# A change to a kernel

A Trainium2 kernel in raw Bass. Each change is traced through the code before it is run; then its result is given, and at the end why.

## The inputs

From the reference program:

~~~python
kernel_name = 'mk_gps_d1_gnn_r8_5b1157'
~~~

The reference program's inputs, by name, type and shape:

~~~text
x: float32 [1250, 768]
src: int32 [40000]
dst: int32 [40000]
edge_type_3: int32 [40000]
L0_gnn_W1: float32 [3, 768, 768]
L0_gnn_q1: float32 [768, 4]
L0_gnn_k1: float32 [768, 4]
L0_gnn_b1: float32 [768]
L0_gnn_W2: float32 [3, 768, 768]
L0_gnn_q2: float32 [768, 1]
L0_gnn_k2: float32 [768, 1]
L0_gnn_b2: float32 [768]
L0_mix_W_qkv: float32 [768, 2304]
L0_mix_b_qkv: float32 [2304]
L0_mix_W_out: float32 [768, 768]
L0_mix_b_out: float32 [768]
L0_ffn_weight_t: int8 [768, 768]
L0_ffn_bias: float32 [768]
~~~

## The kernel

This version passes the check below. Parts that the changes do not touch are left out, as marked.

~~~python
from contextlib import ExitStack
import concourse.bass as bass
from concourse import mybir
F32 = mybir.dt.float32
F16 = mybir.dt.float16
BF16 = mybir.dt.bfloat16
I32 = mybir.dt.int32
I8 = mybir.dt.int8
U16 = mybir.dt.uint16
ALU = mybir.AluOpType
ACT = mybir.ActivationFunctionType
AX = mybir.AxisListType
ds = bass.ds
P = 128
N = 1250
D = 768
E = 40000
R = 3
H = 4
HD = D // H
K6 = D // P
NB = -(-N // P)
NPAD = NB * P
TAIL = N - (NB - 1) * P
WD = 42
WK = WD * R
NW = -(-N // WD)
ND = NW * WD
DB = 3 * WD
NDB = ND // DB
DTAIL = N - (NDB - 1) * DB
ET = 125
NT = E // ET
NP = NT // 2
# ... lines 35 to 41 stand in the diff
GW = 2 * DB
NG = ND // GW
M2_0 = 1
KEEP = 12800
WT_TILES = 2 * R * K6
# ... lines 47 to 49 left out
def build(nc, x, src, dst, et, W1, q1, k1, b1, W2, q2, k2, b2, Wqkv, bqkv, Wo, bo, wf, bf, W1t, W2t, out):
    ctx = ExitStack()
    with ctx:
        def sem(name):
            return ctx.enter_context(nc.semaphore(name))
# ... lines 55 to 63 left out
        def place(name, shape, dt, offset):
            return nc.alloc_sbuf_tensor_at(name, shape, dt, offset=base + KEEP + -(-offset // 32) * 32)
        ident = keep("ident", [P, P], F32, 4)
# ... lines 67 to 71 left out
        kcol_leak = keep("kcol_leak", [P, NB, R * H], F32, 4)
# ... lines 73 to 90 left out
        xt_hi = place("xt_hi", [P, K6, NPAD], F16, 0)
        xt_lo = place("xt_lo", [P, K6, NPAD], F16, 15360)
# ... lines 93 to 95 left out
        X = place("X", [P, NB, D], F32, 67584)
        KF = place("KF", [P, NB, D], F32, 98304)
        V = place("V", [P, NB, K6, P + 1], F32, 129024)
        QF = place("QF", [P, K6, NPAD], F32, 159984)
        xn = [place(f"xn{j}", [P, D], F32, 159984 + 3072 * j) for j in range(2)]
        ev_t = [place(f"ev_t{j}", [P, CW], F32, 166400 + 1536 * j) for j in range(2)]
        ev_m = [place(f"ev_m{j}", [P, CW], F32, 169600 + 1536 * j) for j in range(2)]
        yt_hi = place("yt_hi", [P, K6, NPAD], F16, 98304)
        yt_lo = place("yt_lo", [P, K6, NPAD], F16, 98304 + 15360)
# ... lines 105 to 115 left out
        ao = [place(f"ao{j}", [P, CW], F32, 145408 + 1536 * j) for j in range(2)]
        bk_bc = place("bk_bc", [P, 2 * D], F32, 190704)
        bsum = place("bsum", [P, D], F32, 196848)
# ... lines 119 to 125 stand in the diff
        oh_s = place("oh_s", [P, OHS, ND], F16, 70656)
        oh_k = place("oh_k", [P, OHS, P], F16, 80736)
        c_row = place("c_row", [P, ND], F32, 81760)
# ... lines 129 to 146 left out
        mr = place("mr", [32, H, WK], F32, 107328)
        al = place("al", [32, R, H, WD], F32, 109344)
        al2 = place("al2", [32, R, H, WD], F32, 111360)
# ... lines 150 to 166 stand in the diff
        p2 = [place(f"p2_{j}", [P, GW], F32, 115712 + 1024 * j) for j in range(2)]
        ph2 = [place(f"ph2_{j}", [P, GW + 4], F16, 117760 + 512 * j) for j in range(2)]
        pl2 = [place(f"pl2_{j}", [P, GW + 4], F16, 118784 + 512 * j) for j in range(2)]
# ... lines 170 to 191 left out
        ps = ctx.enter_context(nc.psum_tensor("ps", [P, 8, 512], F32))
# ... lines 193 to 204 left out
        h_d = scratch("h_d", (ND, D), F32)
        y_d = scratch("y_d", (ND, D), F32)
        def sub(t, i):
            v = t[:, ds(i, 1)]
            if len(v.shape) == 2:
                return v
            names = "abcd"[:len(v.shape) - 2]
            return v.rearrange(f"p o {' '.join(names)} -> p (o {names[0]}) {' '.join(names[1:])}")
# ... lines 213 to 220 left out
        tr_done = sem("tr_done")
        th_done = sem("th_done")
        tl_done = sem("tl_done")
        w_in = [sem(f"w_in{j}") for j in range(2)]
        w_hi_done = sem("w_hi_done")
        w_lo_done = sem("w_lo_done")
        g_done = sem("g_done")
# ... lines 228 to 279 left out
        t_step = sem("t_step")
        tq_st = sem("tq_st")
        xrh_in = [sem(f"xrh_in{j}") for j in range(2)]
# ... lines 283 to 288 stand in the diff
        phi_done = sem("phi_done")
        plo_done = sem("plo_done")
        mm_done = sem("mm_done")
        he_done = sem("he_done")
        hz_step = sem("hz_step")
        hm_step = sem("hm_step")
        hx_step = sem("hx_step")
        hf_done = sem("hf_done")
        h_st = sem("h_st")
        hn_in = [sem(f"hn_in{j}") for j in range(2)]
# ... lines 299 to 344 left out
        def window(eng, w, with_tile0=True):
            tile0 = eng.value_load(tabrow[0:1, ds(4 * w, 1)], min_val=0, max_val=NP - 2) if with_tile0 else None
            count = eng.value_load(tabrow[0:1, ds(4 * w + 1, 1)], min_val=2, max_val=NP)
            first = eng.value_load(tabrow[0:1, ds(4 * w + 2, 1)], min_val=0, max_val=NW * NP)
# ... lines 349 to 351 left out
        def store_xr(sp, m, i, j):
            r, h0 = m // 2, m % 2 * 2
            sp.dma_start(xr_d[h0:h0 + 2, r, ds(i, 1), :, :].rearrange("h o p n -> p (o h) n"),
                         ev[j][:, :, :, :].rearrange("p h s n -> p h (s n)")).then_inc(ev_out[j], 16)
        CH2 = [W2[r, :, c * CW:(c + 1) * CW].rearrange("(k p) n -> p k n", p=P) for r in range(R) for c in range(2)]
        C_Q, C_O, C_X = 4, 6, 8
        C_2 = C_X + 2 * R
        def weights_load(sp, m):
            sp.wait_ge(w_hi_done, C_X + m - 1)
            sp.wait_ge(w_lo_done, C_X + m - 1)
            sp.dma_start(wst[m % 2][:, :, :], CH[C_X + m]).then_inc(w_in[m % 2], 16)
        def load_head(sp, g):
# ... lines 364 to 371 stand in the diff
                         ev2[j][:, :, :]).then_inc(ev_out[j], 16)
        def load_q2(sp, g):
            sp.dma_start(qb2[g % 2][:, :, :, :].rearrange("p s r d -> p (s r) d"),
                         tq2_d[:, :, g * GW:(g + 1) * GW].rearrange("s r d -> (s r) d").unsqueeze(0).to_broadcast([P, 2 * R, GW])
# ... lines 376 to 380 left out
        def store_out(sp, b):
            rows = DB if b < NDB - 1 else DTAIL
# ... lines 383 to 386 left out
        def _(sp):
            for a, arr in enumerate((src, dst, et)):
# ... lines 389 to 461 left out
            with sp.Fori(PW, PW + NB // 2) as v:
# ... lines 463 to 469 left out
            sp.dma_start(b1_bc[:, :], b1.unsqueeze(0).to_broadcast([P, D])).then_inc(b1_in, 16)
            for h in range(H):
                if h >= 2:
                    sp.wait_ge(mm_done, (h - 1) * R * NB + 2)
                loads = ((1,), (), (2,), (3,))[h]
# ... lines 475 to 497 stand in the diff
            for r in range(R):
                sp.dma_start(kbc2[r:WK:R, :], kq2_d[R + r, 0:ND].unsqueeze(0).to_broadcast([WD, ND])).then_inc(k2_in, 16)
            sp.dma_start(qr2[0:NW, :, :], kq2_d[0:R, 0:ND].rearrange("a (w d) -> w a d", d=WD)).then_inc(q2_in, 16)
            def weights_load2(m):
                sp.wait_ge(w_hi_done, C_2 + m - 1)
                sp.wait_ge(w_lo_done, C_2 + m - 1)
                sp.dma_start(wst[m % 2][:, :, :], CH2[m]).then_inc(w_in[m % 2], 16)
            for m in range(2 * R):
                if 2 <= m + 2 < 2 * R:
                    weights_load2(m + 2)
                with sp.Fori(0, NB // 2) as ii:
                    if M2_0 <= m < M2_0 + 3:
                        for jw in range(2):
                            w = 2 * (NB // 2 * (m - M2_0) + ii) + jw
                            sp.wait_ge(mk2_step, 2 * w + 1)
                            sp.dma_start(mb2[jw][0:WK, :], mb_d[ds(w, 1), :, :].rearrange("o p n -> (o p) n")).then_inc(mb_in[jw], 16)
# ... lines 514 to 556 left out
        def _(pool):
# ... lines 558 to 599 left out
            with pool.Fori(0, NB) as i:
                pool.tensor_tensor(sub(X, i), sub(X, i), bsum[:, :], ALU.add).then_inc(xb_done, 1)
# ... lines 602 to 604 left out
            for n in range(K6 * NRG):
                g, p6 = n // K6, n % K6
                pool.wait_ge(y_hi, n + 1)
                pool.tensor_tensor(yt_lo[:, p6, g * RG:(g + 1) * RG], yv[n % 2][:, :], yt_hi[:, p6, g * RG:(g + 1) * RG],
                                   ALU.subtract).then_inc(y_lo, 1)
# ... lines 610 to 615 left out
            pool.wait_ge(b1_in, 16)
            for j in range(2):
                pool.memset(xrh[j][:, :, :, 2 * HD:2 * HD + 1].rearrange("p r b o -> p (r b) o"), 1.0)
# ... lines 619 to 631 stand in the diff
                        for j in range(2):
                            n = (h * R + r) * NB + 2 * ss + j
                            pool.wait_ge(phi_done, n + 1)
                            pool.wait_ge(mm_done, n + 1)
                            pool.tensor_tensor(pl[j][:, 0:ND], pf[j][:, :], ph[j][:, 0:ND], ALU.subtract).then_inc(plo_done, 1)
# ... lines 637 to 646 stand in the diff
            pool.memset(x2[0][:, :, 2 * D:2 * D + 1], 1.0)
            for j in range(2):
                pool.memset(ph2[j][:, GW:GW + 4], 0.0)
# ... lines 650 to 653 left out
            for g in range(NG):
                for r in range(R):
                    with pool.Fori(0, NB // 2) as ss:
                        for j in range(2):
                            n = H * R * NB + (g * R + r) * NB + 2 * ss + j
                            pool.wait_ge(phi_done, n + 1)
                            pool.wait_ge(mm_done, n + 1)
                            pool.tensor_tensor(pl2[j][:, 0:GW], p2[j][:, :], ph2[j][:, 0:GW], ALU.subtract).then_inc(plo_done, 1)
            def add_x(b):
                pool.wait_ge(f_out, 2 * b + 2)
                pool.tensor_tensor(fo[b % 2][0:DB, :], fo[b % 2][0:DB, :], fx[b % 2][0:DB, :], ALU.add).then_inc(fo_done, 1)
# ... lines 665 to 670 left out
        def _(act):
            def w_hi_part(c):
                act.wait_ge(w_in[c % 2], 16 * (c // 2 + 1))
                if c >= 2:
                    weights_free(act, c - 2)
                act.activation(w_hi[c % 2][:, :, :], wst[c % 2][:, :, :], ACT.Copy).then_inc(w_hi_done, 1)
# ... lines 677 to 741 left out
            for p0, p1, chunk in w1_segments():
                with act.Fori(p0, p1) as wi:
                    for jw in range(2):
# ... lines 745 to 753 left out
                        for g in range(3):
                            act.wait_ge(ct_tr, 3 * w + g + 4)
                            if g < 2:
                                act.activation(CT[:, 4 * g:4 * g + 4, :, ds(w * WD, WD)],
                                               ps[:, 3 + g, 0:4 * WK].rearrange("p (i d r) -> p i r d", i=4, r=R), ACT.Copy).then_inc(ct_done, 1)
                            else:
                                rows = ND - (NB - 1) * P
                                act.activation(CT[:, 8, :, ds(w * WD, WD)], ps[:, 5, 0:WK].rearrange("p (d r) -> p r d", r=R), ACT.Copy)
                                act.activation(CT[0:rows, 9, :, ds(w * WD, WD)],
                                               ps[0:rows, 5, WK:2 * WK].rearrange("p (d r) -> p r d", r=R), ACT.Copy).then_inc(ct_done, 1)
                for m in range(split, splittable(p1)):
                    w_hi_part(C_X + m)
                split = splittable(p1)
            with act.Fori(PW, PW + NB // 2) as v:
# ... lines 768 to 812 stand in the diff
                        n = (2 * R + m) * NB + 2 * ii + j
                        act.wait_ge(ev_out[j], 16 * ((2 * R + m) * NB // 2 + ii) + 16)
                        act.wait_ge(g_done, 6 * NB + n + 1)
                        act.activation(ev2[j][:, 1, :], ps[:, 6 + j, 0:CW], ACT.Copy).then_inc(xr_hi, 1)
                if m + 2 < 2 * R:
                    w_hi_part(C_2 + m + 2)
            for g in range(NG):
                for r in range(R):
# ... lines 821 to 827 stand in the diff
                            act.wait_ge(mm_done, n + j + 1)
                            act.activation(ph2[j][:, 0:GW], p2[j][:, :], ACT.Copy).then_inc(phi_done, 1)
            act.wait_ge(wf_in, 32)
            act.activation(wf16[:, :, :], wf8[:, :, :].bitcast(I8), ACT.Copy).then_inc(wf_done, 1)
            for b in range(NDB):
                act.wait_ge(f_tr, b + 1)
                act.activation(fqt[b % 2][:, :, 0:DB], ps16[:, b % 2, 0:K6 * DB].rearrange("p (k n) -> p k n", k=K6), ACT.Copy).then_inc(f_cp, 1)
        @block.vector
        def _(dve):
            dve.sem_inc(tl_done, 4)
# ... lines 838 to 852 left out
            for c, rows in enumerate((P, P, rest)):
                for m, op in enumerate((ALU.min, ALU.max)):
                    last = dve.tensor_reduce(tmm[0:rows, c, m:m + 1], e_key[0:rows, c, :], AX.X, op)
# ... lines 856 to 858 left out
            for c, rows in enumerate((P, P, rest)):
                for m in range(2):
                    last = dve.tensor_scalar(tbc[0:rows, c, m, :], ones[0:rows, 0:32], tmm[0:rows, c, m:m + 1], None, ALU.mult)
# ... lines 862 to 940 left out
            for p6 in range(K6):
                o = p6 % 3 * (P + 1)
                for hf in range(2):
                    h0, h1 = 64 * hf, 64 * hf + 64
                    dve.tensor_copy(kvd[h0:h1, p6, h0:h1], ps[h0:h1, 4 + p6 // 3, o + h0:o + h1])
                    last = dve.tensor_copy(zm[h0:h1, p6, 2 * p6 + hf:2 * p6 + hf + 1], ps[h0:h1, 4 + p6 // 3, o + P:o + P + 1])
# ... lines 947 to 1017 left out
            for p0, p1, chunk in w1_segments():
                with dve.Fori(p0, p1) as wi:
                    tile0, count, first = window(dve, 2 * wi)
                    for jw in range(2):
                        w = 2 * wi + jw
                        with dve.Fori(0, count) as jj:
# ... lines 1024 to 1026 left out
                            for u in range(2):
                                dve.tensor_scalar(oh_s[0:ET, ds(slot + u, 1), :].rearrange("p o n -> p (o n)"), iota_s[0:ET, :],
                                                  srcT[0:ET, ds(t + u, 1)], None, ALU.is_equal)
                                last = dve.tensor_scalar(oh_k[0:ET, ds(slot + u, 1), 0:WK].rearrange("p o n -> p (o n)"), iota_k[0:ET, :],
# ... lines 1031 to 1048 left out
            def softmax_tables(t0, nh, tr_count, q_sem, q_count, mr, qr, al, al2, mx, mx2, tq):
# ... lines 1050 to 1065 left out
                dve.scalar_tensor_tensor(mx[0:NW, :, :], mx2[0:NW, :, :], 1e-2 * BIG, mx2[0:NW, :, :], ALU.is_gt, ALU.mult).then_inc(t_step, 1)
                dve.wait_ge(t_step, t0 + 8)
                tv = tq[0:NW, :, :, :].rearrange("p s (r h) d -> p s r h d", r=R)
                for r in range(R):
                    dve.tensor_tensor(tv[:, 0, r, :, :], qv[:, r, :, :], mx[0:NW, :, :], ALU.subtract).then_inc(t_step, 1)
                    dve.scalar_tensor_tensor(tv[:, 1, r, :, :], qv[:, r, :, :], 0.2, mx[0:NW, :, :], ALU.mult, ALU.subtract).then_inc(t_step, 1)
# ... lines 1072 to 1074 left out
            with dve.Fori(PW + 1, PW + NB // 2) as v:
                for j in range(2):
                    xr_lo_part(2 * v + j, j)
            dve.sem_inc(p_done, 2)
# ... lines 1079 to 1093 stand in the diff
                    a = r * H + h
                    dve.wait_ge(qb_in[i % 2], 16 * (i // 2 + 1))
                    with dve.Fori(0, NB // 2) as ss:
                        n = i * NB + 2 * ss
# ... lines 1098 to 1105 stand in the diff
                            dve.wait_ge(x_done, n + j + 1)
                            dve.wait_ge(plo_done, n + j + 1)
                            dve.scalar_tensor_tensor(pf[j][:, :], vb[j][:, :], 2.0, CT[:, ds(2 * ss + j, 1), r, :].rearrange("p o n -> p (o n)"),
                                                     ALU.min, ALU.mult).then_inc(p_done, 1)
                    if h >= 1 and r == 0:
                        head_z(h - 1)
# ... lines 1112 to 1126 stand in the diff
            for m in range(2 * R):
                if m == M2_0:
                    dve.wait_ge(k2_in, 48)
                with dve.Fori(0, NB // 2) as ii:
                    for j in range(2):
                        dve.wait_ge(xr_hi, (2 * R + m) * NB + 2 * ii + j + 1)
                        dve.tensor_tensor(ev2[j][:, 0, :], ps[:, 6 + j, 0:CW], ev2[j][:, 1, :], ALU.subtract).then_inc(g_free, 1)
                    if M2_0 <= m < M2_0 + 3:
                        for jw in range(2):
# ... lines 1136 to 1139 left out
                            dve.tensor_tensor_reduce(out=tt_junk2[jw][0:WK, :], in0=mb2[jw][0:WK, :], in1=kbc2[0:WK, :], scale=1.0, scalar=2 * BIG,
                                                     op0=ALU.add, op1=ALU.max, accum_out=mk2[jw][0:WK, :]).then_inc(mk2_step, 1)
                            dve.wait_ge(mk2_step, 2 * w + 5)
                            dve.tensor_copy(mkt[0:WK, 0, ds(w, 1)], mk2[jw][0:WK, :]).then_inc(mk2_step, 1)
                if m == 2 * R - 2:
                    softmax_tables(14, 1, 2, q2_in, 16, mr2, qr2, al_2, al2_2, mx_2, mx2_2, tq2)
            def group_out(g):
                dve.wait_ge(mm_done, H * R * NB + (g + 1) * R * NB + 2)
                for b in range(2):
# ... lines 1149 to 1153 left out
                    dve.tensor_scalar(oz[b][0:DB, 0:1], ps[0:DB, bank + 1, CW:CW + 1], 1e-30, None, ALU.max).then_inc(o_step, 1)
                    dve.wait_ge(o_step, k + 1)
                    dve.reciprocal(oz[b][0:DB, 1:2], oz[b][0:DB, 0:1]).then_inc(o_step, 1)
                    dve.wait_ge(o_step, k + 2)
                    for hf in range(2):
                        dve.scalar_tensor_tensor(ot[b][0:DB, hf * CW:(hf + 1) * CW], ps[0:DB, bank + hf, 0:CW], oz[b][0:DB, 1:2],
                                                 ac[b][0:DB, hf * CW:(hf + 1) * CW], ALU.mult, ALU.add).then_inc(o_step, 1)
            for g in range(NG):
                dve.wait_ge(q2b_in[g % 2], 16 * (g // 2 + 1))
                for r in range(R):
                    with dve.Fori(0, NB // 2) as ss:
                        n = H * R * NB + (g * R + r) * NB + 2 * ss
                        for j in range(2):
# ... lines 1167 to 1173 stand in the diff
                            dve.wait_ge(x_done, n + j + 1)
                            dve.wait_ge(plo_done, n + j + 1)
                            dve.scalar_tensor_tensor(p2[j][:, :], v2[j][:, :], 2.0,
                                                     CT[:, ds(2 * ss + j, 1), r, g * GW:(g + 1) * GW].rearrange("p o n -> p (o n)"),
                                                     ALU.min, ALU.mult).then_inc(p_done, 1)
# ... lines 1179 to 1181 left out
            def block_out(b):
# ... lines 1183 to 1186 left out
                for hf in range(2):
                    dve.scalar_tensor_tensor(fo[j][0:DB, hf * CW:(hf + 1) * CW], ps[0:DB, 2 + 2 * j + hf, 0:CW], 0.02 * 0.01,
                                             bf_bc[0:DB, hf * CW:(hf + 1) * CW], ALU.mult, ALU.add).then_inc(f_out, 1)
            for b in range(NDB):
# ... lines 1191 to 1207 left out
        def _(pe):
            pe.wait_ge(consts_done, 4)
            pe.wait_ge(e_step, 4)
            for c, rows in enumerate((P, P, NT - 2 * P)):
# ... lines 1212 to 1214 left out
                for m in range(2):
                    last = pe.transpose(ps[0:32, 6 + m, o], tbc[0:rows, c, m, :], ident[0:rows, 0:rows])
# ... lines 1217 to 1220 left out
            with pe.Fori(0, NB // 2) as ii:
                for j in range(2):
                    i = 2 * ii + j
                    pe.wait_ge(ln_done, i + 1)
                    for hf in range(2):
                        pe.wait_ge(tl_done, 2 * i + hf + 1)
                        for k in range(3):
                            last = pe.transpose(ps[:, 2 * j + hf, k * P:(k + 1) * P], xn[j][:, (3 * hf + k) * P:(3 * hf + k + 1) * P], ident[:, :])
                        last.then_inc(tr_done, 1)
            def product(c, t_hi, t_lo, i, bank):
                hi, lo = w_hi[c % 2], w_lo[c % 2]
                for k in range(K6):
# ... lines 1233 to 1235 left out
                    last = pe.matmul(ps[:, bank, 0:CW], a_lo, hi[:, k, :], start=False, stop=(k == K6 - 1))
# ... lines 1237 to 1247 left out
            for p6 in range(K6):
                o = p6 % 3 * (P + 1)
                for b in range(NB):
                    rows = P if b < NB - 1 else TAIL
                    last = pe.matmul(ps[:, 4 + p6 // 3, o:o + P + 1], KF[0:rows, b, p6 * P:(p6 + 1) * P], V[0:rows, b, p6, :],
# ... lines 1253 to 1255 left out
            def wq_tile(t):
                r, nb = t // K6 % R, t % K6
                pe.wait_ge(wt_in[t % 3], 16 * (t // 3 + 1))
                for k in range(K6):
# ... lines 1260 to 1265 left out
                    last = pe.matmul(o, wt[t % 3][:, k * P:(k + 1) * P], q, start=(t % (WT_TILES // 2) == 0 and k == 0), stop=(nb == K6 - 1),
                                     skip_group_check=True)
                last.then_inc(wt_used, 1)
            for c in range(2):
                cc = C_Q + c
                pe.wait_ge(w_lo_done, cc + 1)
                for fb in range(3):
                    for k in range(K6):
                        w_h, w_l = w_hi[cc % 2][:, k, fb * P:(fb + 1) * P], w_lo[cc % 2][:, k, fb * P:(fb + 1) * P]
                        for step, (w, t) in enumerate(((w_h, xt_hi), (w_h, xt_lo), (w_l, xt_hi))):
                            for g in range(NRG):
# ... lines 1277 to 1279 left out
                                last = pe.matmul(ps[:, g, 0:RG], w, t[:, k, g * RG:(g + 1) * RG], start=(k == 0 and step == 0),
# ... lines 1281 to 1291 left out
            for g in range(NRG):
                for p6 in range(K6):
                    last = pe.matmul(ps[0:2 * K6, g, 0:RG], zm[:, p6, :], QF[:, p6, g * RG:(g + 1) * RG], start=(p6 == 0), stop=(p6 == K6 - 1))
# ... lines 1295 to 1307 left out
            def node_columns(hi, lo, n):
                for i in range(NB):
                    o = ps[:, 4, i * n:(i + 1) * n]
                    for k in range(K6):
# ... lines 1312 to 1314 left out
                        last = pe.matmul(o, a_lo, hi[:, k, :], start=False, stop=(k == K6 - 1), skip_group_check=True)
                last.then_inc(kc_done, 1)
            def node_rows(hi, lo, n):
                for g in range(NRG):
                    for k in range(K6):
                        for step, (w, t) in enumerate(((hi, xt_hi), (hi, xt_lo), (lo, xt_hi))):
                            last = pe.matmul(ps[0:n, g, 0:RG], w[:, k, :], t[:, k, g * RG:(g + 1) * RG], start=(k == 0 and step == 0),
# ... lines 1322 to 1336 left out
            def count_window(w, count, first):
                def tile(jj, start, stop):
                    pe.wait_ge(oh_rdy, first + jj + 1)
                    for u in range(2):
                        slot = (first + jj) % (OHS // 2) * 2 + u
                        for q in range(3):
                            last = pe.matmul(ps[:, q, 0:ND // 3], oh_k[0:ET, ds(slot, 1), :].rearrange("p o n -> p (o n)"),
# ... lines 1344 to 1351 left out
            for p0, p1, chunk in w1_segments():
# ... lines 1353 to 1355 left out
                with pe.Fori(p0, p1) as wi:
                    _, count, first = window(pe, 2 * wi, False)
                    for jw in range(2):
# ... lines 1359 to 1367 left out
                        for g in range(3):
                            pe.wait_ge(ct_done, 3 * w + g + 1)
                            for i in range(4 * g, min(4 * g + 4, NB)):
                                n = min(P, ND - i * P)
                                last = pe.transpose(ps[0:n, 3 + g, (i - 4 * g) * WK:(i - 4 * g + 1) * WK], c_row[0:WK, i * P:i * P + n], ident[0:WK, 0:WK])
# ... lines 1373 to 1381 left out
            for h in range(H):
                last = pe.transpose(ps[0:NW, 0, h * WK:(h + 1) * WK], mkt[0:WK, h, :], ident[0:WK, 0:WK])
            last.then_inc(t_tr, 1)
            last_products(PW + 1, PW + NB // 2)
            pe.wait_ge(one_done, 2)
            def unit_products(h, r, s, j, first, last_unit):
                rows = xrh[h % 2][:, r, :, :]
                lo = rows[:, ds(s, 1), 0:HD].rearrange("p o n -> p (o n)")
                hi = rows[:, ds(s, 1), HD:2 * HD + 1].rearrange("p o n -> p (o n)")
                for b in range(NDB):
                    o = b % 2 * (HD + 1)
                    out_hi, out_lo = ps[:, b // 2, o:o + HD + 1], ps[:, b // 2, o:o + HD]
                    p_hi, p_lo = ph[j][:, b * DB:b * DB + P], pl[j][:, b * DB:b * DB + P]
                    pe.matmul(out_hi, p_hi, hi, start=(first and b % 2 == 0), stop=False, skip_group_check=True)
                    pe.matmul(out_lo, p_hi, lo, start=False, stop=False, skip_group_check=True)
                    mm = pe.matmul(out_hi, p_lo, hi, start=False, stop=last_unit, skip_group_check=True)
                mm.then_inc(mm_done, 1)
# ... lines 1399 to 1405 stand in the diff
                        unit_products(h, r, s, s, s == 0, False)
                    with pe.Fori(1 if r == 0 else 0, NB // 2) as ss:
# ... lines 1408 to 1426 stand in the diff
                cc = C_2 + m
                pe.wait_ge(w_lo_done, cc + 1)
                with pe.Fori(0, NB // 2) as ii:
                    for j in range(2):
                        pe.wait_ge(g_free, 12 * NB + m * NB + 2 * ii + j + 1)
                        product(cc, xt_hi, xt_lo, 2 * ii + j, 6 + j).then_inc(g_done, 1)
                if m == 2 * R - 2:
                    pe.wait_ge(mk2_step, 2 * NW + 4)
                    pe.wait_ge(kr_out, 2 * NRG)
                    pe.transpose(ps[0:NW, 0, 0:WK], mkt[0:WK, 0, :], ident[0:WK, 0:WK]).then_inc(t_tr, 1)
            pe.wait_ge(one_done, 4)
            pe.wait_ge(t_step, 16)
            def unit_products2(g, r, s, j, first):
                rows = x2[r]
                def cols(a, b):
                    return rows[:, ds(s, 1), a:b].rearrange("p o n -> p (o n)")
# ... lines 1443 to 1480 left out
            for b in range(NDB):
# ... lines 1482 to 1484 left out
                for k in range(K6):
                    last = pe.transpose(ps16[:, b % 2, k * DB:(k + 1) * DB], fq[b % 2][0:DB, k * P:(k + 1) * P], ident16[0:DB, 0:DB])
# ... lines 1487 to 1515 left out
~~~

## The check

Each version is built for the chip and then run in the instruction-level simulator with its race detector on. The run must end, and the outputs must be finite and agree with the reference within bounds. A version can fail by a data race, a semaphore race, a deadlock, NaN or inf, wrong values, a read of memory that it has not written, or a refusal by the build. The simulator fills memory that was never written with NaN and refuses most reads of bytes that still belong to an earlier tile.

## Change 1, to the kernel above

~~~diff
--- before.py
+++ after.py
@@ -35,7 +35,8 @@
 CW = 384
 XH = 2 * HD + 2
 XR2 = 2 * D + 2
-V2_0 = 2 * H * R * NB
+V2_0 = 3 * H * R * NB // 2
+PARTS = ((0, 6), (6, NDB))
 NRG = 4
 RG = NPAD // NRG
 BIG = -1e30
@@ -119,7 +120,7 @@
         b2_bc0 = place("b2_bc0", [P, D], F32, 173056)
         ev = [place(f"ev{j}", [P, 2, 2, HD], F16, 67584 + 1536 * j) for j in range(2)]
         ev2 = [place(f"ev2_{j}", [P, 2, CW], F16, 67584 + 1536 * j) for j in range(2)]
-        hn = [place(f"hn{j}", [P, D], F32, 70784 + 3072 * j) for j in range(2)]
+        hn = [place(f"hn{j}", [P, NDB, CW], F32, 72288 + 15360 * j) for j in range(2)]
         kq2 = place("kq2", [2 * R, NPAD], F32, 82944)
         CT = place("CT", [P, NB, R, ND], U16, 124160)
         assert 124160 + NB * R * ND * 2 <= 202600
@@ -150,17 +151,17 @@
         mx = place("mx", [32, H, WD], F32, 113376)
         mx2 = place("mx2", [32, H, WD], F32, 114048)
         tq = place("tq", [32, 2, R * H, WD], F32, 114720)
-        xrh = [place(f"xrh{j}", [P, R, NB, XH], F16, (72064, 0)[j]) for j in range(2)]
-        qbc = [place(f"qbc{j}", [P, 2, ND], F32, 95232 + 10080 * j) for j in range(2)]
+        xrh = [place(f"xrh{j}", [P, R, NB, XH], F16, (72288, 0)[j]) for j in range(2)]
+        qbc = [place(f"qbc{j}", [P, 2, ND], F32, 95456 + 10080 * j) for j in range(2)]
         vb = [place(f"vb{j}", [P, ND], F32, 23168 + 5056 * j) for j in range(2)]
         pf = [place(f"pf{j}", [P, ND], F32, 33280 + 5056 * j) for j in range(2)]
         ph = [place(f"ph{j}", [P, ND + 4], F16, 43392 + 2528 * j) for j in range(2)]
         pl = [place(f"pl{j}", [P, ND + 4], F16, 48448 + 2528 * j) for j in range(2)]
-        he = place("he", [P, NDB, HD + 1], F32, 53504)
-        he_z = place("he_z", [P, NDB, 1], F32, 123072)
-        he_m = place("he_m", [P, NDB, HD], F32, 61312)
-        he_e = place("he_e", [P, NDB, HD], F32, 115392)
-        b1_bc = place("b1_bc", [P, D], F32, 68992)
+        he = place("he", [P, NDB, HD + 1], F32, 53760)
+        he_z = place("he_z", [P, NDB, 1], F32, 123296)
+        he_m = place("he_m", [P, NDB, HD], F32, 61536)
+        he_e = place("he_e", [P, NDB, HD], F32, 115616)
+        b1_bc = place("b1_bc", [P, D], F32, 69216)
         x2 = [place(f"x2_{r}", [P, NB, XR2], F16, (70784, 0, 30784)[r]) for r in range(R)]
         qb2 = [place(f"qb2_{j}", [P, 2, R, GW], F32, 101568 + 6048 * j) for j in range(2)]
         v2 = [place(f"v2_{j}", [P, GW], F32, 113664 + 1024 * j) for j in range(2)]
@@ -283,6 +284,7 @@
         qb_in = [sem(f"qb_in{j}") for j in range(2)]
         b1_in = sem("b1_in")
         one_done = sem("one_done")
+        leak_done = sem("leak_done")
         v_step = sem("v_step")
         x_done = sem("x_done")
         p_done = sem("p_done")
@@ -364,8 +366,11 @@
             sp.dma_start(xrh[g % 2][:, :, :, 0:2 * HD].rearrange("p r b n -> p (r b) n"),
                          xr_d[g].rearrange("r b p n -> p (r b) n")).then_inc(xrh_in[g % 2], 16)
         def store_h(sp, h):
-            sp.wait_ge(hf_done, h + 1)
-            sp.dma_start(h_d[:, h * HD:(h + 1) * HD].rearrange("(b p) n -> p b n", p=DB), he_m[0:DB, :, :]).then_inc(h_st, 16)
+            for q, (b0, b1) in enumerate(PARTS):
+                sp.wait_ge(hf_done, 2 * h + q + 1)
+                sp.dma_start(h_d[b0 * DB:b1 * DB, h * HD:(h + 1) * HD].rearrange("(b p) n -> p b n", p=DB), he_m[0:DB, b0:b1, :]).then_inc(h_st, 16)
+        def load_h(sp, hf):
+            sp.dma_start(hn[hf][0:DB, :, :], h_d[:, hf * CW:(hf + 1) * CW].rearrange("(b p) n -> p b n", p=DB)).then_inc(hn_in[hf], 16)
         def store_x2(sp, m, i, j):
             r, hf = m // 2, m % 2
             sp.dma_start(x2_d[r, ds(i, 1), :, :].rearrange("o p (s n) -> p (o s) n", s=2)[:, :, hf * CW:(hf + 1) * CW],
@@ -475,23 +480,22 @@
                 for r in range(R):
                     i = h * R + r
                     if i >= 2:
-                        sp.wait_ge(v_step, 2 * (i - 1) * NB)
+                        sp.wait_ge(v_step, 3 * (i - 1) * NB // 2)
                     sp.dma_start(qbc[i % 2][:, :, :], tq_d[:, r * H + h, :].unsqueeze(0).to_broadcast([P, 2, ND])).then_inc(qb_in[i % 2], 16)
                     if r == 0:
                         for g in loads:
                             load_head(sp, g)
                 if h >= 1:
                     store_h(sp, h - 1)
-            store_h(sp, H - 1)
-            sp.wait_ge(h_st, 16 * H)
+            sp.wait_ge(h_st, 16 * 4)
+            sp.wait_ge(mm_done, (H - 1) * R * NB + 2)
+            load_h(sp, 0)
             sp.wait_ge(mm_done, H * R * NB + 2)
             for m in range(2):
                 sp.dma_start(wst[m][:, :, :], CH2[m]).then_inc(w_in[m], 16)
-            with sp.Fori(0, NDB // 2) as ii:
-                for j in range(2):
-                    b = 2 * ii + j
-                    sp.wait_ge(tl_done, 2 * NB + 2 * b + 2)
-                    sp.dma_start(hn[j][0:DB, :], h_d[ds(b * DB, DB), :]).then_inc(hn_in[j], 16)
+            store_h(sp, H - 1)
+            sp.wait_ge(h_st, 16 * 2 * H)
+            load_h(sp, 1)
             sp.wait_ge(kr_out, 2 * NRG)
             sp.dma_start(kq2_d[:, :], kq2[:, :]).then_inc(kq2_st, 16)
             sp.wait_ge(kq2_st, 16)
@@ -619,13 +623,16 @@
                 pool.memset(ph[j][:, ND:ND + 4], 0.0)
                 pool.memset(pl[j][:, ND:ND + 4], 0.0).then_inc(one_done, 1)
             def head_tail(h):
-                pool.wait_ge(hz_step, 2 * h + 2)
-                if h >= 1:
-                    pool.wait_ge(h_st, 16 * h)
-                pool.tensor_tensor(he_m[0:DB, :, :], he[0:DB, :, 0:HD], he_z[0:DB, :, :].to_broadcast([DB, NDB, HD]), ALU.mult).then_inc(hm_step, 1)
-                pool.wait_ge(hm_step, 2 * h + 1)
-                pool.tensor_tensor(he_m[0:DB, :, :], he_m[0:DB, :, :], b1_bc[0:DB, h * HD:(h + 1) * HD].unsqueeze(1).to_broadcast([DB, NDB, HD]),
-                                   ALU.add).then_inc(hm_step, 1)
+                for q, (b0, b1) in enumerate(PARTS):
+                    n = b1 - b0
+                    pool.wait_ge(hz_step, 4 * h + 2 * q + 2)
+                    if h >= 1:
+                        pool.wait_ge(h_st, 32 * h)
+                    pool.tensor_tensor(he_m[0:DB, b0:b1, :], he[0:DB, b0:b1, 0:HD], he_z[0:DB, b0:b1, :].to_broadcast([DB, n, HD]),
+                                       ALU.mult).then_inc(hm_step, 1)
+                    pool.wait_ge(hm_step, 4 * h + 2 * q + 1)
+                    pool.tensor_tensor(he_m[0:DB, b0:b1, :], he_m[0:DB, b0:b1, :], b1_bc[0:DB, h * HD:(h + 1) * HD].unsqueeze(1).to_broadcast([DB, n, HD]),
+                                       ALU.add).then_inc(hm_step, 1)
             for h in range(H):
                 for r in range(R):
                     with pool.Fori(0, NB // 2) as ss:
@@ -637,10 +644,10 @@
                     if r == 0 and h >= 1:
                         head_tail(h - 1)
             head_tail(H - 1)
-            pool.wait_ge(h_st, 16 * H)
             pool.wait_ge(mm_done, H * R * NB + 2)
             pool.memset(xt_hi[:, :, ND:NPAD], 0.0)
             pool.memset(xt_lo[:, :, ND:NPAD], 0.0).then_inc(pad_done, 1)
+            pool.wait_ge(h_st, 32 * H)
             for m in range(2 * R):
                 w_lo_part(C_2 + m)
             pool.wait_ge(tq_st, 32)
@@ -768,45 +775,65 @@
                 for j in range(2):
                     xr_hi_part(2 * v + j, v, j)
             def head_tail(h):
-                act.wait_ge(hm_step, 2 * h + 2)
+                for q, (b0, b1) in enumerate(PARTS):
+                    act.wait_ge(hm_step, 4 * h + 2 * q + 2)
+                    if h >= 1:
+                        act.wait_ge(hf_done, 2 * h)
+                    act.activation(he_e[0:DB, b0:b1, :], he_m[0:DB, b0:b1, :], ACT.Relu, scale=-1.0).then_inc(hx_step, 1)
+                    act.wait_ge(hx_step, 6 * h + 3 * q + 1)
+                    act.activation(he_e[0:DB, b0:b1, :], he_e[0:DB, b0:b1, :], ACT.Exp, scale=-1.0).then_inc(hx_step, 1)
+                    act.activation(he[0:DB, b0:b1, 0:HD], he_m[0:DB, b0:b1, :], ACT.Relu).then_inc(hx_step, 1)
+            def head_sums(h):
+                act.wait_ge(mm_done, (h + 1) * R * NB + 2)
                 if h >= 1:
-                    act.wait_ge(hf_done, h)
-                act.activation(he_e[0:DB, :, :], he_m[0:DB, :, :], ACT.Relu, scale=-1.0).then_inc(hx_step, 1)
-                act.wait_ge(hx_step, 3 * h + 1)
-                act.activation(he_e[0:DB, :, :], he_e[0:DB, :, :], ACT.Exp, scale=-1.0).then_inc(hx_step, 1)
-                act.activation(he[0:DB, :, 0:HD], he_m[0:DB, :, :], ACT.Relu).then_inc(hx_step, 1)
+                    act.wait_ge(hf_done, 2 * h)
+                for b0, b1 in PARTS:
+                    act.activation(he[0:DB, b0:b1, :].rearrange("p (a b) n -> p a (b n)", b=2), ps[0:DB, b0 // 2:b1 // 2, 0:2 * (HD + 1)],
+                                   ACT.Copy).then_inc(he_done, 1)
+            def exponentials(h, r, ss):
+                i = h * R + r
+                n = i * NB + 2 * ss
+                act.wait_ge(p_done, n + 2)
+                act.activation(vb[1][:, :], qbc[i % 2][:, 1, :], ACT.Identity, bias=sub(kcol_leak, 2 * ss + 1)[:, r * H + h:r * H + h + 1]).then_inc(leak_done, 1)
+                for j in range(2):
+                    act.wait_ge(v_step, 3 * (i * NB // 2 + ss) + 2 + j)
+                    act.activation(vb[j][:, :], vb[j][:, :], ACT.Exp).then_inc(x_done, 1)
+            def hi_parts(h, r, ss):
+                n = (h * R + r) * NB + 2 * ss
+                for j in range(2):
+                    act.wait_ge(p_done, n + j + 3)
+                    act.wait_ge(mm_done, n + j + 1)
+                    act.activation(ph[j][:, 0:ND], pf[j][:, :], ACT.Copy).then_inc(phi_done, 1)
             for h in range(H):
                 for r in range(R):
-                    with act.Fori(0, NB // 2) as ss:
-                        n = (h * R + r) * NB + 2 * ss
-                        for j in range(2):
-                            act.wait_ge(v_step, 2 * (n + j) + 2)
-                            act.activation(vb[j][:, :], vb[j][:, :], ACT.Exp).then_inc(x_done, 1)
-                        for j in range(2):
-                            act.wait_ge(p_done, n + j + 3)
-                            act.wait_ge(mm_done, n + j + 1)
-                            act.activation(ph[j][:, 0:ND], pf[j][:, :], ACT.Copy).then_inc(phi_done, 1)
+                    act.wait_ge(qb_in[(h * R + r) % 2], 16 * ((h * R + r) // 2 + 1))
+                    if h >= 1 and r == 0:
+                        exponentials(h, r, 0)
+                        head_sums(h - 1)
+                        hi_parts(h, r, 0)
+                    with act.Fori(1 if h >= 1 and r == 0 else 0, NB // 2) as ss:
+                        exponentials(h, r, ss)
+                        hi_parts(h, r, ss)
                     if r == 1 and h >= 1:
                         head_tail(h - 1)
-                act.wait_ge(mm_done, (h + 1) * R * NB + 2)
-                if h >= 1:
-                    act.wait_ge(hf_done, h)
-                act.activation(he[0:DB, :, :].rearrange("p (a b) n -> p a (b n)", b=2), ps[0:DB, 0:NDB // 2, 0:2 * (HD + 1)], ACT.Copy).then_inc(he_done, 1)
+            head_sums(H - 1)
+            def ht_hi(hf):
+                with act.Fori(0, NDB // 2) as ii:
+                    for j in range(2):
+                        n = hf * NDB + 2 * ii + j
+                        act.wait_ge(tr_done, 2 * NB + n + 1)
+                        act.activation(xt_hi[:, 3 * hf:3 * hf + 3, ds((2 * ii + j) * DB, DB)],
+                                       ps[:, j, 0:3 * DB].rearrange("p (k n) -> p k n", k=3), ACT.Copy).then_inc(th_done, 1)
+            w_hi_part(C_2)
+            ht_hi(0)
             head_tail(H - 1)
-            w_hi_part(C_2)
-            w_hi_part(C_2 + 1)
-            with act.Fori(0, NDB // 2) as ii:
-                for j in range(2):
-                    for hf in range(2):
-                        b = 2 * ii + j
-                        act.wait_ge(tr_done, 2 * NB + 2 * b + hf + 1)
-                        act.activation(xt_hi[:, 3 * hf:3 * hf + 3, ds(b * DB, DB)],
-                                       ps[:, 2 * j + hf, 0:3 * DB].rearrange("p (k n) -> p k n", k=3), ACT.Copy).then_inc(th_done, 1)
+            ht_hi(1)
             for g in range(NRG):
                 act.wait_ge(kr_done, NRG + g + 1)
                 act.activation(kq2[:, g * RG:(g + 1) * RG], ps[0:2 * R, g, 0:RG], ACT.Copy).then_inc(kr_out, 1)
             act.wait_ge(kc_free, 2)
             act.activation(kcol_leak[:, :, 0:R], kcol[:, :, 0:R], ACT.Copy, scale=0.2).then_inc(kl_done, 1)
+            w_hi_part(C_2 + 1)
             for m in range(2 * R):
                 with act.Fori(0, NB // 2) as ii:
                     for j in range(2):
@@ -821,7 +848,7 @@
                     with act.Fori(0, NB // 2) as ss:
                         n = H * R * NB + (g * R + r) * NB + 2 * ss
                         for j in range(2):
-                            act.wait_ge(v_step, 2 * (n + j) + 2)
+                            act.wait_ge(v_step, V2_0 + 2 * (n - H * R * NB + j) + 2)
                             act.activation(v2[j][:, :], v2[j][:, :], ACT.Exp).then_inc(x_done, 1)
                         for j in range(2):
                             act.wait_ge(p_done, n + j + 3)
@@ -1079,15 +1106,15 @@
             dve.sem_inc(plo_done, 2)
             dve.sem_inc(mm_done, 2)
             def head_z(h):
-                dve.wait_ge(he_done, h + 1)
-                dve.tensor_scalar(he_z[0:DB, :, :], he[0:DB, :, HD:HD + 1], 1e-30, None, ALU.max).then_inc(hz_step, 1)
-                dve.wait_ge(hz_step, 2 * h + 1)
-                dve.reciprocal(he_z[0:DB, :, :], he_z[0:DB, :, :]).then_inc(hz_step, 1)
+                for q, (b0, b1) in enumerate(PARTS):
+                    dve.wait_ge(he_done, 2 * h + q + 1)
+                    dve.tensor_scalar(he_z[0:DB, b0:b1, :], he[0:DB, b0:b1, HD:HD + 1], 1e-30, None, ALU.max).then_inc(hz_step, 1)
+                    dve.wait_ge(hz_step, 4 * h + 2 * q + 1)
+                    dve.reciprocal(he_z[0:DB, b0:b1, :], he_z[0:DB, b0:b1, :]).then_inc(hz_step, 1)
             def head_out(h):
-                dve.wait_ge(hx_step, 3 * h + 3)
-                for b in range(0, NDB, 5):
-                    last = dve.scalar_tensor_tensor(he_m[0:DB, b:b + 5, :], he_e[0:DB, b:b + 5, :], -1.0, he[0:DB, b:b + 5, 0:HD], ALU.add, ALU.add)
-                last.then_inc(hf_done, 1)
+                for q, (b0, b1) in enumerate(PARTS):
+                    dve.wait_ge(hx_step, 6 * h + 3 * q + 3)
+                    dve.scalar_tensor_tensor(he_m[0:DB, b0:b1, :], he_e[0:DB, b0:b1, :], -1.0, he[0:DB, b0:b1, 0:HD], ALU.add, ALU.add).then_inc(hf_done, 1)
             for h in range(H):
                 for r in range(R):
                     i = h * R + r
@@ -1098,8 +1125,11 @@
                         for j in range(2):
                             s = 2 * ss + j
                             dve.wait_ge(p_done, n + j + 1)
-                            dve.tensor_scalar(vb[j][:, :], qbc[i % 2][:, 1, :], sub(kcol_leak, s)[:, a:a + 1], None, ALU.add).then_inc(v_step, 1)
-                            dve.wait_ge(v_step, 2 * (n + j) + 1)
+                            if j == 0:
+                                dve.tensor_scalar(vb[j][:, :], qbc[i % 2][:, 1, :], sub(kcol_leak, s)[:, a:a + 1], None, ALU.add).then_inc(v_step, 1)
+                                dve.wait_ge(v_step, 3 * (i * NB // 2 + ss) + 1)
+                            else:
+                                dve.wait_ge(leak_done, i * NB // 2 + ss + 1)
                             dve.scalar_tensor_tensor(vb[j][:, :], qbc[i % 2][:, 0, :], sub(kcol, s)[:, a:a + 1], vb[j][:, :],
                                                      ALU.add, ALU.max).then_inc(v_step, 1)
                         for j in range(2):
@@ -1112,15 +1142,17 @@
                     if h >= 1 and r == 1:
                         head_out(h - 1)
             head_z(H - 1)
+            def ht_lo(hf):
+                with dve.Fori(0, NDB // 2) as ii:
+                    for j in range(2):
+                        n = hf * NDB + 2 * ii + j
+                        dve.wait_ge(th_done, 2 * NB + n + 1)
+                        dve.tensor_tensor(xt_lo[:, 3 * hf:3 * hf + 3, ds((2 * ii + j) * DB, DB)],
+                                          ps[:, j, 0:3 * DB].rearrange("p (k n) -> p k n", k=3),
+                                          xt_hi[:, 3 * hf:3 * hf + 3, ds((2 * ii + j) * DB, DB)], ALU.subtract).then_inc(tl_done, 1)
+            ht_lo(0)
             head_out(H - 1)
-            with dve.Fori(0, NDB // 2) as ii:
-                for j in range(2):
-                    for hf in range(2):
-                        b = 2 * ii + j
-                        dve.wait_ge(th_done, 2 * NB + 2 * b + hf + 1)
-                        dve.tensor_tensor(xt_lo[:, 3 * hf:3 * hf + 3, ds(b * DB, DB)],
-                                          ps[:, 2 * j + hf, 0:3 * DB].rearrange("p (k n) -> p k n", k=3),
-                                          xt_hi[:, 3 * hf:3 * hf + 3, ds(b * DB, DB)], ALU.subtract).then_inc(tl_done, 1)
+            ht_lo(1)
             dve.wait_ge(kc_done, 2)
             dve.tensor_copy(kcol[:, :, 0:R], ps[:, 4, 0:NB * 2 * R].rearrange("p (i n) -> p i n", i=NB)[:, :, R:2 * R]).then_inc(kc_free, 1)
             dve.sem_inc(mk2_step, 4)
@@ -1167,7 +1199,7 @@
                             s = 2 * ss + j
                             dve.wait_ge(p_done, n + j + 1)
                             dve.tensor_scalar(v2[j][:, :], qb2[g % 2][:, 1, r, :], sub(kcol_leak, s)[:, r:r + 1], None, ALU.add).then_inc(v_step, 1)
-                            dve.wait_ge(v_step, 2 * (n + j) + 1)
+                            dve.wait_ge(v_step, V2_0 + 2 * (n - H * R * NB + j) + 1)
                             dve.scalar_tensor_tensor(v2[j][:, :], qb2[g % 2][:, 0, r, :], sub(kcol, s)[:, r:r + 1], v2[j][:, :],
                                                      ALU.add, ALU.max).then_inc(v_step, 1)
                         for j in range(2):
@@ -1399,7 +1431,7 @@
             for h in range(H):
                 pe.wait_ge(xrh_in[h % 2], 16 * (h // 2 + 1))
                 if h >= 1:
-                    pe.wait_ge(he_done, h)
+                    pe.wait_ge(he_done, 2 * h)
                 for r in range(R):
                     for s in range(2 if r == 0 else 0):
                         pe.wait_ge(plo_done, (h * R + r) * NB + s + 3)
@@ -1408,19 +1440,16 @@
                         for j in range(2):
                             pe.wait_ge(plo_done, (h * R + r) * NB + 2 * ss + j + 3)
                             unit_products(h, r, 2 * ss + j, j, False, False)
-            pe.wait_ge(he_done, H)
+            pe.wait_ge(he_done, 2 * H)
+            for hf in range(2):
+                pe.wait_ge(hn_in[hf], 16)
+                for b in range(NDB):
+                    pe.wait_ge(tl_done, 2 * NB + hf * NDB + b + 3)
+                    for k in range(3):
+                        last = pe.transpose(ps[:, b % 2, k * DB:(k + 1) * DB], hn[hf][0:DB, b, k * P:(k + 1) * P], ident[0:DB, 0:DB])
+                    last.then_inc(tr_done, 1)
+            pe.wait_ge(tl_done, 4 * NB + 4)
             pe.wait_ge(pad_done, 1)
-            with pe.Fori(0, NDB // 2) as ii:
-                for j in range(2):
-                    b = 2 * ii + j
-                    pe.wait_ge(hn_in[j], 16 * ii + 16)
-                    for hf in range(2):
-                        pe.wait_ge(tl_done, 2 * NB + 2 * b + hf + 1)
-                        for k in range(3):
-                            last = pe.transpose(ps[:, 2 * j + hf, k * DB:(k + 1) * DB], hn[j][0:DB, (3 * hf + k) * P:(3 * hf + k + 1) * P],
-                                                ident[0:DB, 0:DB])
-                        last.then_inc(tr_done, 1)
-            pe.wait_ge(tl_done, 4 * NB + 4)
             node_rows(wqk2_hi, wqk2_lo, 2 * R)
             node_columns(wqk2_hi, wqk2_lo, 2 * R)
             for m in range(2 * R):
~~~

### Trace

1. Hunks in order.
 - `V2_0` becomes 3·H·R·NB//2 = 180; `PARTS` = (0,6),(6,10).
 - `hn` becomes two [P,10,384] F32 tiles at 72288 and 87648.
 - `xrh[0]`, `qbc`, `he`, `he_z`, `he_m`, `he_e`, `b1_bc` move by 224 or 256 bytes.
 - New semaphore `leak_done`.
 - `store_h` is split in two; new `load_h`.
 - SP: new `v_step` waits, early `load_h(0)`, weight loads before `store_h(3)`.
 - Pool: `head_tail` in parts; the `h_st` wait moves after the pad memsets.
 - ACT: `exponentials` makes the leaky term for j=1; `head_sums` is deferred; `ht_hi` runs by halves; the second `w_hi_part` moves later.
 - DVE: matching `v_step`/`leak_done` counts, parts, `ht_lo`.
 - PE: `he_done` doubled; transposes on banks 0 and 1.

2. Layout, in bytes. NB=NDB=10, ND=1260, DB=126, HD=192, XH=386. `pl` ends at 48448+5056 = 53504. `he` 53760 + 10·193·4 = 61480; `he_m` 61536..69216; `b1_bc` 69216..72288; `xrh[0]` 72288 + 23160 = 95448; `qbc` 95456..115616; `he_e` ..123296; `he_z` ..123336; `CT` at 124160. Every new offset is a multiple of 32, so `place` adds no rounding. These tiles are disjoint. `tq` (114720..118752) overlaps `qbc[1]` and `he_e`, but `qbc` is loaded from `tq_d`, which is stored from `tq`. Some older tiles in this range are left out.

3. `hn[0]` is 72288..87648, inside `xrh[0]`. Can `load_h(0)` overwrite live rows? `sp.wait_ge(mm_done, (H - 1) * R * NB + 2)` is 92; with the base of 2 that is 90 units, heads 0 to 2. Head 3 reads `xrh[1]`. The Trainium skill states that matmuls complete in program order, so the last matmul's increment covers the unit. `qbc[0]` begins at 95456, above `hn[0]`. `hn[1]` (87648..103008) does reach `qbc[0]`, but its load waits for `h_st` 128, after head 3 is finished everywhere. `kq2` (82944..88064) overlaps both, and ACT writes it only after `kr_done`, behind all the transposes on PE.

4. `h_st` has six DMAs or more on one semaphore. Could store 2 satisfy the wait of 64 in place of store 1? The skill warns that DMAs in flight sharing a semaphore can do exactly that. `store_h(2)` waits for `hf_done` 5, which comes after Pool's `head_tail(2)`, which first did `pool.wait_ge(h_st, 16·4)` in the form `32 * h`. So store 2 is issued only after the full 64. Likewise store 1 needs `hf_done` 3, behind Pool's wait of 32. The waits of 32, 64, 96, 128 each cover everything issued so far. `load_h(0)` reads columns 0:384 while store 2 may write 384:576: disjoint bytes.

5. `v_step` per pair k = 5i+ss: DVE adds 3k+1 (j=0 add), 3k+2, 3k+3. DVE waits 3k+1 after the add; ACT waits 3k+2+j. First: 1, 2, 3. Middle, i=6, ss=0, k=30: 91, 92, 93. Last, k=59: 178, 179, 180 = `V2_0`. Layer two waits 180+2(n−120+j)+1, so n=120, j=0 gives 181, its first add. SP's wait 15(i−1) means units 0 to i−2 are complete, and qbc[i%2] was last used by i−2. ACT's read of it is covered too, since DVE's j=1 op waited for `leak_done`.

6. `leak_done`: ACT adds one per call in (h, r, ss) order; DVE waits for i·5+ss+1. At i=0, ss=0 that is 1; at the last, 60. Does ACT overwrite `vb[1]` too soon? `act.wait_ge(p_done, n + 2)` with base 2 means units 0..n−1 have multiplied, including the last reader n−1. DVE's own `vb[0]` write waits for p_done n+1, covering n−2. ACT waits for `qb_in` before reading `qbc`. Its bias is a per-partition [P,1] F32 operand, legal by the skill. The layer-one `kcol_leak` writer is left out; DVE's first read stood at the same point, and no printed line shows ACT unordered with that write.

7. Does the deferred `head_sums` deadlock? At h=1, r=0 ACT runs `exponentials(1,0,0)`: p_done 32 needs units 0..29 multiplied, whose hi parts ACT has already issued. Then mm_done 32 needs PE to finish head 0, which depends only on those units. PE then waits for `he_done` 2 before head 1, and `hi_parts` feeds it. DVE multiplies units 30 and 31 after x_done and plo_done 31, 32, already reached by Pool. The loop then starts at ss=1. The order holds.

8. `he` reuse: `head_sums(2)` at h=3 waits for `hf_done` 4, from `head_out(1)` at h=2. `head_sums(3)` waits for 6, from `head_out(2)` after r=1 of h=3. PSUM slices 0:3 and 3:5 match block parts 6 and 4, and PE waits for both.

9. Part counters: hz_step values 4h+2q+1, +2; hm_step the same; hx_step 6h+3q+1..3; hf_done 2h+q+1; he_done 2h+q+1. For h=3, q=1: 15 and 16; 22 to 24; 8; 8. Each producer adds on one engine in order. The in-place reciprocal, bias add and `Exp` each wait for their producer. `head_out` waits for the third hx step before overwriting `he_m`.

10. Transposes: n = 10·hf+b, bank n%2. `tl_done` stands at 24 on entry (4 plus 20). PE waits n+23: n=0 gives 23, n=1 24, n=2 25, i.e. subtraction of n=0 done; n=19 gives 42. The final wait 44 is all 20. ACT waits tr_done 21+n, DVE th_done 21+n. Three F32 transposes take 378·4 = 1512 bytes, within one bank. Between halves DVE goes to `head_out(3)`, which waits for ACT's `head_tail(3)`, which follows `ht_hi(0)`. PE may wait for `hn_in[1]`, which waits for the stores; SP is waiting only for `hf_done` 7 and 8. No cycle closes. `xt_hi`/`xt_lo` lie over `xrh[1]` and `vb`, both finished at mm_done 122. PE checks `pad_done` before `node_rows`.

11. Weights now load before `he` is finished. The placements of `wst`, `w_hi` and `w_lo` are left out. The gap from 30720 to 67584 is 36864 bytes, exactly 2·9216 + 4·4608. If they fill it in that order, `w_hi[0]` is 49152..53760 and stops where `he` now begins. `w_hi[1]` and `w_lo`, which would touch `he` and `he_m`, are written after `ht_hi(1)` and `h_st` 128. The moved `he` and waits fit that order, though it is not printed. `weights_load2(3)` waits for w_hi_done 16, which ACT reaches before its loop over m, so that does not block.

12. Ranking: no printed line yields a failure. The riskiest new access is `load_h(0)` over `xrh[0]` while head 3 runs, closed by the mm_done wait of 92 and by Pool's chained `h_st` waits. What remains open is left-out placement of weights and older tables. The forecast is a pass.

Verdict before the run: it passes the check (chance of passing: 86 in 100).

### Result

The version passed the check.

## Why change 1 passed

A near version failed with a data race:

~~~text
RaceCondition: Single-core race (core 0)
READ(he_m_169) without proper synchronization with prior op WRITE(w_lo0_79) which is Pool instruction #237, but this READ is only synchronized with Pool instructions through #232.
Prior Instruction I-1759 :  PL TensorTensor wait:S[g_done]>=110 out=[dt.float16@w_lo0_79_set:[[2304, 128], [1, 2304]]] in=[dt.float32@wst0_75_set:[[2304, 128], [1, 2304]], dt.float16@w_hi0_77_set:[[2304, 128], [1, 2304]]] op=AluOpType.subtract  update:S[w_lo_done]++1
[cut]
~~~

From that version to this one:

~~~diff
--- before.py
+++ after.py
@@ -648,4 +648,5 @@
             pool.memset(xt_hi[:, :, ND:NPAD], 0.0)
             pool.memset(xt_lo[:, :, ND:NPAD], 0.0).then_inc(pad_done, 1)
+            pool.wait_ge(h_st, 32 * H)
             for m in range(2 * R):
                 w_lo_part(C_2 + m)
@@ -827,5 +828,4 @@
             ht_hi(0)
             head_tail(H - 1)
-            w_hi_part(C_2 + 1)
             ht_hi(1)
             for g in range(NRG):
@@ -834,4 +834,5 @@
             act.wait_ge(kc_free, 2)
             act.activation(kcol_leak[:, :, 0:R], kcol[:, :, 0:R], ACT.Copy, scale=0.2).then_inc(kl_done, 1)
+            w_hi_part(C_2 + 1)
             for m in range(2 * R):
                 with act.Fori(0, NB // 2) as ii:
~~~

For `w_lo0` it holds because Pool does not start the layer-two weight remainders until all of the last head's stores of `he_m` have landed. The change lets SP load `CH2` and ACT run `w_hi_part(C_2)` before `head_tail(H - 1)`, so nothing in those steps holds back `w_lo_part(C_2)`.

The near version's message names that write: Pool's subtract into `w_lo0`, unordered with a READ of `he_m`. The placement of `w_lo0` is left out, but the message shows that it shares bytes with `he_m`. Which read it was is not named; likely candidates are ACT's two Relu reads and the DMAs of `store_h(H - 1)`.

The first hunk of the near diff adds the line that decides it for the reported write into `w_lo0`: `pool.wait_ge(h_st, 32 * H)`, that is 128 = 8 DMAs times 16. The DMAs wait for `hf_done` 7 and 8, which follow ACT's reads, so 128 covers both candidates. The passing kernel before the change had the same protection as `pool.wait_ge(h_st, 16 * H)`, ahead of the pad memsets.

The rule comes from the message (the race detector wants the write ordered with the read) and from the Trainium skill: only the full increment says that a DMA's data has landed.

On a chip. No chip run of this version is shown, and a pass in the simulator leaves that open.

The trace in hindsight. The forecast was right. Step 11 decided it: it placed `w_lo` over `he` and `he_m` and closed that with `h_st` 128, but its layout rested on left-out placements. The message confirms only the `w_lo0`/`he_m` overlap; `w_hi[1]` over `he` stays inferred.

Step 7, "`x_done` and `plo_done` 31, 32, already reached by Pool", is false: ACT's `Exp` increments `x_done`; Pool increments only `plo_done` of the two.

Step 10, "SP is waiting only for `hf_done` 7 and 8", is false: `sp.wait_ge(h_st, 16 * 2 * H)` also stands before `load_h(1)`. The 128 comes from the stores themselves, so no cycle closes.

Step 4, "each cover everything issued so far", is false for SP's wait of 64: `store_h(sp, 2)` is issued before it and is not covered. What makes `load_h(0)` safe there is the disjoint columns that the step names next.

Step 12 ranked `load_h(0)` as riskiest, while the near run broke at `w_lo0`. Step 6's `kcol_leak` writer is left out; the pass settles it for the simulator only.

To carry over. When a change starts a next phase's buffer fills earlier, list each tile whose bytes they share and check that the fill is ordered, directly or through a chain of waits, after that tile's last reads and writes have completed, here by Pool's wait for the store DMAs' full `h_st` count.
